# A change to a kernel

A Trainium2 kernel in raw Bass. Each change is traced through the code before it is run; then its result is given, and at the end why.

## The inputs

The reference program's inputs, by name, type and shape:

~~~text
x: float32 [50000, 128]
src: int32 [25000]
dst: int32 [25000]
edge_attr3_4x1: float32 [25000, 4, 1]
edge_attr_70: float32 [25000, 70]
L0_gnn_Wf: float32 [449, 128]
L0_gnn_bf: float32 [128]
L0_gnn_Wq: float32 [128, 128]
L0_gnn_Wk: float32 [128, 128]
L0_gnn_Wa: float32 [128, 1]
L0_gnn_Wu: float32 [128, 128]
L0_gnn_bu: float32 [128]
~~~

## The kernel

This version passes the check below. Parts that the changes do not touch are left out, as marked.

~~~python
from contextlib import ExitStack
import concourse.bass as bass
from concourse import mybir
F32 = mybir.dt.float32
F16 = mybir.dt.float16
I32 = mybir.dt.int32
ALU = mybir.AluOpType
ACT = mybir.ActivationFunctionType
N = 50000
E = 25000
D = 128
H = 4
HF = D // H
EF = 65
Q = 4
ST = Q * 128
NS = -(-E // ST)
NT = NS * Q
NP = NT * 128
HALF = NT // 2
TAIL = E - (NT - 1) * 128
ZP, ZR = 96, 11
ROWS = NS * ZP * ZR
ACT0, SP0 = 16, 8
ACT_STEPS = 4
ACT_BLOCKS = ACT0 + 3 * ACT_STEPS
assert ROWS >= N + ST
AW = D + 4
XW = D + 1
EPS = 1e-5
C = 392
M = 128 * C
ZROW = M
UR = ZROW + 8
B = 8
NB = C // B
CH = C // 2
SN = 512
SHIFT = 15
BIAS = 256
EP, EC = 125, 200
PAD_CODE = (N + BIAS) << SHIFT
PAD = 2.0 ** ((PAD_CODE >> 23) - 127) * (1 + (PAD_CODE & 0x7FFFFF) / 2.0 ** 23)
HI = 98
HG = 4
NHG = 2 * EC // HG
HR = 8
CODES = 25
R = 6
NCH = (N // 128) // R
NMAIN = NCH * R * 128
NREST = N - NMAIN
FLIPS = {k: 2 if k == 9 else 1 for k in range(1, 17)}
EARLY = [(k, j) for k in range(1, 10) for j in range(k - 1, -1, -1)]
PER_STEP = 9
TURN0 = len(EARLY) // PER_STEP
TURNS = 14
HIST0 = TURN0 + TURNS - 1
GROUPS = 4
HISTN = NHG // GROUPS
NSUM = 10
AHEAD = 9
def sort_before(k):
    return 1 + sum(FLIPS[i] + 2 * i + (2 if i >= 10 else 0) for i in range(1, k))
def sort_at(k):
    return k * (k - 1) // 2 % 2
def turn_at(q):
    k = 10 + q // 2
    n = sort_before(k) + FLIPS[k]
    if q % 2 == 0:
        return k, sort_at(k), n
    return k, (sort_at(k) + 1 + k - 9) % 2, n + 1 + 2 * (k - 9)
def build(nc, x, src, dst, e_in, ea_in, Wf, bf, Wq, Wk, Wa, Wu, bu, out):
    key_rows = nc.dram_tensor("key_rows", (NP,), I32).ap()
    agg = nc.dram_tensor("agg", (ROWS, AW), F32).ap()
    x1 = nc.dram_tensor("x1", (N, XW), F32).ap()
    edge_d = nc.dram_tensor("edge_d", (E, 8), F32).ap()
    sorted_d = nc.dram_tensor("sorted_d", (128 * SN,), F32).ap()
    row_of = nc.dram_tensor("row_of", (HI * 512,), I32).ap()
    u = [nc.dram_tensor(f"u{i}", (UR, D), F32).ap() for i in range(3)]
    total = [nc.dram_tensor(f"total{i}", (UR, D), F32).ap() for i in range(3)]
    with ExitStack() as ctx:
        def sb(name, shape, dt=F32, stage=None):
            return (stage or ctx).enter_context(nc.sbuf_tensor(name, shape, dt))
        def sem(name):
            return ctx.enter_context(nc.semaphore(name))
        psum = ctx.enter_context(nc.psum_tensor("psum", [128, 4096], F32))
# ... lines 88 to 91 left out
        after = sb("after", [128, 128])
# ... lines 93 to 98 left out
        before = sb("before", [128, Q, ST])
# ... lines 100 to 189 left out
        DECODE = HIST0 + 5
        PREFIX = HIST0 + 1 + HISTN
        with nc.Block() as block:
# ... lines 193 to 272 left out
            def _(g):
# ... lines 274 to 279 left out
                def scatter(s):
                    g.wait_ge(sc_done, s + 1)
                    g.wait_ge(r_copied, s + 1)
                    if s >= 1:
                        g.wait_ge(scat[(s - 1) % 2], ((s - 1) // 2 + 1) * 64)
                    else:
                        g.wait_ge(agg_zeroed, (ACT_BLOCKS + 4) * 16)
                        g.wait_ge(agg_cleared, (NS - ACT_BLOCKS) * 16)
                    for j in range(Q):
                        g.indirect_dma_start(agg[:, :], bass.IndirectOffsetOnAxis(
                            ap=sc_idx[:, s * Q + j:s * Q + j + 1], axis=0),
                            summed[s % NSUM][:, j, :], None, compute_op=ALU.add).then_inc(scat[s % 2], 16)
                g.wait_ge(key_set, 2)
                put_away = 0
                for s in range(NS):
                    if s >= 3:
                        g.wait_ge(turned, s - 2)
                    for j in range(Q):
                        g.indirect_dma_start(xs[s % 3][:, j, :], None, x[:, :], bass.IndirectOffsetOnAxis(
                            ap=node_idx[:, s * Q + j:s * Q + j + 1], axis=0)).then_inc(x_in[s % 3], 16)
                    if s >= AHEAD and put_away < s - 2:
                        scatter(put_away)
                        put_away += 1
                    for j in range(Q):
                        c = NT + s * Q + j
                        g.indirect_dma_start(xd[s % 3][:, j, :], None, x[:, :], bass.IndirectOffsetOnAxis(
                            ap=node_idx[:, c:c + 1], axis=0)).then_inc(x_in[s % 3], 16)
                    if s >= AHEAD and put_away <= s - 2:
                        scatter(put_away)
                        put_away += 1
# ... lines 310 to 315 left out
            def _(pe):
# ... lines 317 to 326 left out
                def add_up(s):
                    pe.wait_ge(same_set, s + 1)
                    pe.wait_ge(z_ready, s + 1)
                    if s >= 1:
                        pe.wait_ge(r_copied, s)
                    for b in range(Q):
                        for a in range(Q):
                            t = pe.matmul(r_bank[b // 2][:, b % 2 * AW:(b % 2 + 1) * AW],
                                          same[s % 2][:, a, b * 128:(b + 1) * 128], za[s % 2][:, a, :],
                                          start=(a == 0), stop=(a == Q - 1))
                    t.then_inc(r_done, 1)
                def turn(q):
                    k, a, n = turn_at(q)
                    pe.wait_ge(srt_set, n)
                    for i in range(4):
                        c = slice(i * 128, (i + 1) * 128)
                        t = pe.transpose(side[:, c], srt[a][:, c], ident[:, :])
                    t.then_inc(srt_turned, 1)
                def count(n):
                    pe.wait_ge(hi_set, n + 1)
                    pe.wait_ge(lo_set, (n + 1) * HG)
                    for i in range(HG):
                        t = pe.matmul(side[0:HI, :], hot_hi[n % HR][:, i, :], sign_lo[n % HR][:, i, :],
                                      start=(n == 0 and i == 0), stop=(n == NHG - 1 and i == HG - 1))
                    t.then_inc(counted, 1)
                for s in range(NS):
# ... lines 353 to 357 left out
                    for j in range(Q):
                        c = slice(j * 128, (j + 1) * 128)
                        pe.transpose(t_src[:, c], xs[i][:, j, :], ident[:, :])
                        pe.transpose(t_dst[:, c], xd[i][:, j, :], ident[:, :])
# ... lines 362 to 368 left out
                    for j in range(Q):
                        c = slice(j * 128, (j + 1) * 128)
                        pe.matmul(b_h[:, c], xs_t[:, c], w_src[:, 0, :], start=True, stop=False)
                        pe.matmul(b_h[:, c], xd_t[:, c], w_dst[:, :], start=False, stop=False)
# ... lines 373 to 392 left out
            def _(act):
# ... lines 394 to 399 left out
                def clear(n):
                    act.dma_start(agg[n * ZP * ZR:(n + 1) * ZP * ZR, :].rearrange("(p r) w -> p (r w)", p=ZP),
                                  zero[:, :]).then_inc(agg_zeroed, 16)
                for n in range(ACT0):
                    clear(n)
                def copy_sums(s):
                    act.wait_ge(r_done, s + 1)
                    if s >= NSUM:
                        act.wait_ge(scat[s % 2], ((s - NSUM) // 2 + 1) * 64)
                    act.copy(summed[s % NSUM][:, 0:2, :], r_bank[0][:, 0:2 * AW].rearrange("p (j w) -> p j w", j=2)
                             ).then_inc(half_copied, 1)
                    act.wait_ge(half_copied, s + 1)
                    act.copy(summed[s % NSUM][:, 2:4, :], r_bank[1][:, 0:2 * AW].rearrange("p (j w) -> p j w", j=2)
                             ).then_inc(r_copied, 1)
                def signs(s, i0, i1):
                    if not HIST0 <= s < HIST0 + HISTN:
                        return
                    for i in range(i0, i1):
                        n = (s - HIST0) * GROUPS + i // HG
                        c = n * HG + i % HG
                        if i % HG == 0 and n >= HR:
                            act.wait_ge(counted, n - HR + 1)
                        act.activation(sign_lo[n % HR][:, i % HG, :], pos[0:EP, :], ACT.Sign, bias=lo_up[:, c:c + 1]
                                       ).then_inc(lo_set, 1)
# ... lines 424 to 451 left out
            def _(v):
# ... lines 453 to 519 left out
                def compare(a, s, n):
                    v.wait_ge(srt_set, n)
                    lo, hi = (srt[a][:, :].rearrange("p (g t s) -> p g t s", t=2, s=s)[:, :, i, :] for i in range(2))
                    lo_out, hi_out = (srt[1 - a][:, :].rearrange("p (g t s) -> p g t s", t=2, s=s)[:, :, i, :]
                                      for i in range(2))
                    v.tensor_tensor(lo_out, lo, hi, ALU.min).then_inc(srt_set, 1)
                    v.tensor_tensor(hi_out, lo, hi, ALU.max).then_inc(srt_set, 1)
                def flip(k):
                    v.wait_ge(srt_set, sort_before(k))
                    t = srt[sort_at(k)]
                    if k == 1:
                        part_k = t[:, :].rearrange("p (n q s) -> p n q s", q=4, s=1)[:, :, 2:4, :]
                        v.tensor_scalar(part_k, part_k, -1.0, None, ALU.mult).then_inc(srt_set, 1)
                    elif k <= 8:
                        part_k = t[:, :].rearrange("p (n q s) -> p n q s", q=4, s=2 ** (k - 1))[:, :, 1:3, :]
                        v.tensor_scalar(part_k, part_k, -1.0, None, ALU.mult).then_inc(srt_set, 1)
                    elif k == 9:
                        v.tensor_scalar(t[:, 0:256], t[:, 0:256], sgn[:, 0:1], None, ALU.mult).then_inc(srt_set, 1)
                        v.tensor_scalar(t[:, 256:512], t[:, 256:512], sgn[:, 0:1], -1.0, ALU.mult, ALU.mult
                                        ).then_inc(srt_set, 1)
                    elif k < 16:
                        v.tensor_scalar(t[:, :], t[:, :], sgn[:, k - 10:k - 9], sgn[:, k - 9:k - 8],
                                        ALU.mult, ALU.mult).then_inc(srt_set, 1)
                    else:
                        v.tensor_scalar(t[:, :], t[:, :], sgn[:, 6:7], None, ALU.mult).then_inc(srt_set, 1)
                def sort_some(s):
# ... lines 546 to 558 left out
                    for i, j in enumerate(bits):
                        compare((1 - a + i) % 2, 2 ** j, n + 1 + 2 * i)
                    if q % 2 == 1 and k < 16:
                        flip(k + 1)
                def high_parts(s):
                    for n in range((s - HIST0) * GROUPS, (s - HIST0 + 1) * GROUPS):
                        if n >= HR:
                            v.wait_ge(counted, n - HR + 1)
                        v.tensor_tensor(hot_hi[n % HR][:, :, :],
                                        pos[0:EP, 0:HI].unsqueeze(1).to_broadcast([EP, HG, HI]),
                                        hi_f[:, n * HG:(n + 1) * HG].unsqueeze(2).to_broadcast([EP, HG, HI]),
                                        ALU.is_equal).then_inc(hi_set, 1)
                def take_counts():
                    v.wait_ge(counted, NHG)
                    v.tensor_copy(balance[:, :], side[0:HI, :]).then_inc(cnt_set, 1)
                    v.wait_ge(cnt_set, 1)
                    v.tensor_scalar(cum[:, :], balance[:, :], balance[:, 511:512], 0.5, ALU.add, ALU.mult
                                    ).then_inc(cnt_set, 1)
                    v.wait_ge(cnt_set, 2)
                    v.tensor_copy(cnt[:, 0:1], cum[:, 0:1]).then_inc(cnt_set, 1)
                    v.tensor_tensor(cnt[:, 1:512], cum[:, 1:512], cum[:, 0:511], ALU.subtract).then_inc(cnt_set, 1)
# ... lines 580 to 613 left out
                def chains():
                    v.wait_ge(key0_done, 1)
                    v.scalar_tensor_tensor(chain[:, :], side[:, 128:256], keyf[:, C - 1:C], after[:, :],
                                           ALU.is_equal, ALU.mult).then_inc(dec_set, 1)
                for s in range(NS):
                    i, par = s % 3, s % 2
                    tile = slice(s * Q, (s + 1) * Q)
                    v.wait_ge(attr_in[i], s // 3 * 16 + (48 if s == NS - 1 else 16))
                    v.tensor_scalar(mask[:, :], attr[i][:, :, 0], 8.0, None, ALU.is_lt).then_inc(mask_set, 1)
# ... lines 623 to 655 left out
                    for j in range(Q):
                        c = slice(j * 128, (j + 1) * 128)
                        v.tensor_scalar(act_f[:, c], act_f[:, c], -1.0, mask[:, j:j + 1], ALU.add, ALU.mult
                                        ).then_inc(act_set, 1)
                    v.wait_ge(act_set, s * (Q + 1) + Q + 1)
                    v.wait_ge(n_earlier, s + 1)
                    for j in range(Q):
                        c = slice(j * 128, (j + 1) * 128)
                        v.tensor_tensor_reduce(junk[:, 0, c], b_t[:, c], act_f[:, c], 1.0, 0.0, ALU.mult, ALU.add,
                                               logit[:, j:j + 1]).then_inc(logit_set, 1)
# ... lines 666 to 706 left out
        def shape(s):
            return (NREST, 1) if s == NCH else (128, R)
        def chunk(a, s, w):
            if s == NCH:
                return a[NMAIN:N, 0:w].rearrange("(p r) f -> p r f", r=1)
            v = a[0:NMAIN, 0:w].rearrange("(p c r) f -> p c r f", p=128, r=R)[:, s, :, :]
            return v
        def norm_sems(tag):
            return (*(sem(tag + n) for n in ("res_set", "stat_set", "mv_set", "log_set", "rstd_set", "shift_set",
                                             "normed_set")), [sem(f"{tag}written{i}") for i in range(2)])
        def moments(v, s, sems):
            P, RR = shape(s)
            res_set, stat_set, mv_set, log_set, rstd_set, shift_set, normed_set, written = sems
            v.wait_ge(res_set, s + 1)
            for r in range(RR):
                t = v.bn_stats(stats[0:P, r, :], res[s % 4][0:P, r, :])
            t.then_inc(stat_set, 1)
            v.wait_ge(stat_set, s + 1)
            for r in range(RR):
                t = v.bn_aggr(mv[s % 4][0:P, r, :], stats[0:P, r, :])
            t.then_inc(mv_set, 1)
        def root(act, s, sems):
            P, RR = shape(s)
            res_set, stat_set, mv_set, log_set, rstd_set, shift_set, normed_set, written = sems
            act.wait_ge(mv_set, s + 1)
            act.activation(log_v[s % 2][0:P, 0:RR], mv[s % 4][0:P, 0:RR, 1], ACT.Ln, bias=eps_t[0:P, 0:1]
                           ).then_inc(log_set, 1)
            act.wait_ge(log_set, s + 1)
            act.activation(rstd[s % 4][0:P, 0:RR], log_v[s % 2][0:P, 0:RR], ACT.Exp, scale=-0.5).then_inc(rstd_set, 1)
        def shifts(v, s, sems):
            P, RR = shape(s)
            res_set, stat_set, mv_set, log_set, rstd_set, shift_set, normed_set, written = sems
            v.wait_ge(rstd_set, s + 1)
            v.scalar_tensor_tensor(shift[s % 4][0:P, 0:RR], mv[s % 4][0:P, 0:RR, 0], -1.0, rstd[s % 4][0:P, 0:RR],
                                   ALU.mult, ALU.mult).then_inc(shift_set, 1)
        def scale(act, s, sems, rows=None):
            P, RR = shape(s)
            res_set, stat_set, mv_set, log_set, rstd_set, shift_set, normed_set, written = sems
            act.wait_ge(shift_set, s + 1)
            if s >= 2:
                act.wait_ge(written[s % 2], s // 2 * 16)
            for r in range(RR):
                t = act.activation(normed[s % 2][0:P, r, 0:D], res[s % 4][0:P, r, :], ACT.Identity,
                                   bias=shift[s % 4][0:P, r:r + 1], scale=rstd[s % 4][0:P, r:r + 1])
            if rows is None:
                t.then_inc(normed_set, 1)
            else:
                at = fin_rest[:, :] if s == NCH else rows[:, s * R:s * R + R]
                act.copy(normed[s % 2][0:P, 0:RR, D].bitcast(I32), at).then_inc(normed_set, 1)
        def put(sp, s, sems, to, w=D):
            P, RR = shape(s)
            res_set, stat_set, mv_set, log_set, rstd_set, shift_set, normed_set, written = sems
            sp.wait_ge(normed_set, s + 1)
            sp.dma_start(chunk(to, s, w), normed[s % 2][0:P, 0:RR, 0:w]).then_inc(written[s % 2], 16)
        def xcv(slot, P, RR, w):
            return xc[slot][0:P, 0:RR * w].rearrange("p (r f) -> p r f", r=RR)
        chunk_in = [sem(f"n_chunk_in{i}") for i in range(4)]
        xa_t_set, decay_set, xa_set, xa_turned, node_mm = (sem("n_" + n) for n in (
            "xa_t_set", "decay_set", "xa_set", "xa_turned", "node_mm"))
        edge_in = [sem(f"n_edge_in{i}") for i in range(2)]
        far_set, far_i_set = sem("n_far_set"), sem("n_far_i_set")
        wt_set, last_done, cont_set = sem("n_wt_set"), sem("n_last_done"), sem("n_cont_set")
        n_sems = norm_sems("n_")
        n_res, n_normed, n_written = n_sems[0], n_sems[6], n_sems[7]
        def halves(s):
            return 1 if s == NCH else 2
        def node_sync(sp):
            for s in range(NCH + 1):
                P, RR = shape(s)
                if s >= 4:
                    sp.wait_ge(n_res, s - 3)
                sp.dma_start(xcv(s % 4, P, RR, D), chunk(x, s, D)).then_inc(chunk_in[s % 4], 16)
                sp.dma_start(ag[s % 4][0:P, 0:RR, :], chunk(agg, s, AW)).then_inc(chunk_in[s % 4], 16)
                if s >= 4:
                    put(sp, s - 4, n_sems, x1, XW)
            for s in range(NCH - 3, NCH + 1):
                put(sp, s, n_sems, x1, XW)
        def node_gpsimd(g):
            for c in range(C):
                g.indirect_dma_start(edge_s[:, c, :], None, edge_d[:, :], bass.IndirectOffsetOnAxis(
                    ap=edge_id[:, c:c + 1], axis=0)).then_inc(edge_in[c // CH], 16)
            for i in range(2):
                g.wait_ge(n_written[i], (NCH + 2 - i) // 2 * 16)
        def node_scalar(act):
            act.preload_act_table_set("natural_log_exp_and_others")
            for s in range(NCH + 4):
                if s <= NCH:
                    P, RR = shape(s)
                    act.wait_ge(chunk_in[s % 4], s // 4 * 32 + 32)
                    act.activation(decay[0:P, s % 4, 0:RR], ag[s % 4][0:P, 0:RR, D], ACT.Exp, scale=-1.0
                                   ).then_inc(decay_set, 1)
                if 2 <= s <= NCH + 2:
                    root(act, s - 2, n_sems)
                if s >= 3:
                    scale(act, s - 3, n_sems, fin_idx)
                if s <= NCH:
                    act.wait_ge(xa_turned, s + 1)
                    if s >= 1:
                        act.wait_ge(node_mm, s)
                    b = 4 * (s % 2)
                    for h in range(halves(s)):
                        c = min(RR - 4 * h, 4) * 128
                        act.copy(xa_t[:, h * 512:h * 512 + c], bank[b + h][:, 0:c]).then_inc(xa_t_set, 1)
        def node_tensor(pe):
            for s in range(NCH + 1):
                P, RR = shape(s)
                b = 4 * (s % 2)
                pe.wait_ge(xa_set, s + 1)
                for r in range(RR):
                    t = pe.transpose(bank[b + r // 4][:, r % 4 * 128:r % 4 * 128 + P], xa[0:P, r, :],
                                     ident[0:P, 0:P])
                t.then_inc(xa_turned, 1)
                if s >= 2:
                    pe.wait_ge(n_res, s - 1)
                for h in range(halves(s)):
                    c = min(RR - 4 * h, 4)
                    pe.matmul(bank[b + 2 + h][0:P, 0:c * 128], first_row[:, 0:P],
                              bu4[:, 0:c, :].rearrange("p r f -> p (r f)"), start=True, stop=False)
                pe.wait_ge(xa_t_set, s * 2 + halves(s))
                for r in range(RR):
                    o = bank[b + 2 + r // 4][0:P, r % 4 * 128:r % 4 * 128 + 128]
                    t = pe.matmul(o, xa_t[:, r * 128:r * 128 + P], wu[:, :], start=False,
                                  stop=(r % 4 == 3 or r == RR - 1))
                t.then_inc(node_mm, 1)
            pe.wait_ge(wt_set, 9)
            pe.matmul(bank[0][:, 0:H], chain[:, :], e_last[:, :], start=True, stop=True).then_inc(last_done, 1)
        def node_vector(v):
            def make_xa(s):
                P, RR = shape(s)
                v.wait_ge(decay_set, s + 1)
                if s >= 1:
                    v.wait_ge(xa_turned, s)
                for r in range(RR):
                    t = v.scalar_tensor_tensor(xa[0:P, r, :], ag[s % 4][0:P, r, 0:D],
                                               decay[0:P, s % 4, r:r + 1], xcv(s % 4, P, RR, D)[:, r, :],
                                               ALU.mult, ALU.add)
                t.then_inc(xa_set, 1)
            def make_res(s):
                P, RR = shape(s)
                b = 4 * (s % 2)
                v.wait_ge(node_mm, s + 1)
                if s >= 4:
                    v.wait_ge(n_normed, s - 3)
                for h in range(halves(s)):
                    c = min(RR - 4 * h, 4)
                    t = v.tensor_tensor(res[s % 4][0:P, 4 * h:4 * h + c, :],
                                        xcv(s % 4, P, RR, D)[:, 4 * h:4 * h + c, :],
                                        bank[b + 2 + h][0:P, 0:c * 128].rearrange("p (r f) -> p r f", f=128),
                                        ALU.add)
                t.then_inc(n_res, 1)
                moments(v, s, n_sems)
            for s in range(NCH + 3):
                if s <= NCH:
                    make_xa(s)
                if s >= 2:
                    shifts(v, s - 2, n_sems)
                if 1 <= s <= NCH + 1:
                    make_res(s - 1)
            for i in range(2):
                cs = slice(i * CH, (i + 1) * CH)
                v.wait_ge(edge_in[i], CH * 16)
                v.tensor_tensor(far[:, cs], edge_s[:, cs, 0], keyf[:, cs], ALU.subtract).then_inc(far_set, 1)
                v.wait_ge(far_set, i + 1)
                v.tensor_scalar(far_i[:, cs], far[:, cs], 0.0, None, ALU.max).then_inc(far_i_set, 1)
            v.memset(cross_sum[:, :], 0.0)
            v.tensor_tensor(differ[:, :], far[:, :], keyf[:, :], ALU.not_equal).then_inc(wt_set, 1)
            for h in range(H):
                v.tensor_tensor_scan(e_sum[:, h, :], cont[:, :], edge_s[:, :, 1 + h], 0.0, ALU.mult, ALU.add
                                     ).then_inc(wt_set, 1)
            v.wait_ge(wt_set, 5)
            for h in range(H):
                v.tensor_copy(e_last[:, h:h + 1], e_sum[:, h, C - 1:C]).then_inc(wt_set, 1)
            v.wait_ge(n_res, NCH + 1)
            v.tensor_tensor(wt, edge_s[:, :, 1:1 + H], differ[:, :].unsqueeze(2).to_broadcast([128, C, H]),
                            ALU.mult).then_inc(wt_set, 1)
            v.wait_ge(last_done, 1)
            v.tensor_copy(e_carry[:, :], bank[0][:, 0:H]).then_inc(wt_set, 1)
            v.wait_ge(wt_set, 11)
            for h in range(H):
                v.scalar_tensor_tensor(e_sum[:, h, :], in_first[:, :], e_carry[:, h:h + 1], e_sum[:, h, :],
                                       ALU.mult, ALU.add).then_inc(wt_set, 1)
            v.wait_ge(wt_set, 15)
            v.scalar_tensor_tensor(e_sum[:, :, :], e_sum[:, :, :], 0.0, e_sum[:, :, :],
                                   ALU.is_equal, ALU.add).then_inc(wt_set, 1)
            v.wait_ge(wt_set, 16)
            v.reciprocal(e_sum[:, :, :], e_sum[:, :, :]).then_inc(wt_set, 1)
            v.wait_ge(wt_set, 17)
            v.tensor_copy(inv[:, :, :], e_sum[:, :, :].rearrange("p h c -> p c h"))
            v.tensor_copy(cont_in[:, :], cont[:, :]).then_inc(cont_set, 1)
            v.wait_ge(cont_set, 1)
            v.memset(cont_in[:, :].rearrange("p (b j) -> p b j", j=B)[:, :, 0], 0.0).then_inc(cont_set, 1)
            v.memset(cont_in[:, C - B // 2:C - B // 2 + 1], 0.0).then_inc(cont_set, 1)
            for h in range(H):
                v.tensor_tensor_reduce(junk[:, h, 0:C], e_sum[:, h, :], is_end[:, :], 1.0, 0.0, ALU.mult, ALU.add,
                                       inv_first[:, h:h + 1]).then_inc(wt_set, 1)
            v.wait_ge(wt_set, 21)
        gx = [sb(f"gx{i}", [128, B * XW], F32, held) for i in range(4)]
        z_all = psum[:, 0:B * D]
        goes_on = [sb(f"goes_on{i}", [128, B * D], F32, held) for i in range(2)]
        shared = bank[7].rearrange("p (j f) -> p j f", f=D)
        last_z = sb("last_z", [128, D], F32, held)
        PIECES = [(b, 0, B) for b in range(NB - 1)] + [(NB - 1, 0, B // 2), (NB - 1, B // 2, B)]
        NPC = len(PIECES)
        RUNS = 2 * NPC - 1
        us = [sb(f"us{i}", [128, B, D], F32, held) for i in range(3)]
        tp = [sb(f"tp{i}", [128, B, D], F32, held) for i in range(3)]
        tn = [sb(f"tn{i}", [128, B, D], F32, held) for i in range(3)]
        cross = sb("cross", [128, D], F32, held)
        g_in = [sem(f"h_g_in{i}") for i in range(4)]
        t_in = [sem(f"h_t_in{i}") for i in range(3)]
        u_out = [sem(f"h_u_out{i}") for i in range(3)]
        t_out = [sem(f"h_t_out{i}") for i in range(3)]
        (g_part, z_part, us_part, tn_part, u_part_out, t_part_out) = (
            sem("h_" + n) for n in ("g_part", "z_part", "us_part", "tn_part", "u_part_out", "t_part_out"))
        (z_set, run_set, us_set, shared_set, tn_set, row_kept, last_kept, carried, x_set, x_out, on_set) = (
            sem("h_" + n) for n in ("z_set", "run_set", "us_set", "shared_set", "tn_set", "row_kept",
                                    "last_kept", "carried", "x_set", "x_out", "on_set"))
        def hop(h):
            source = x1 if h == 0 else u[h - 1]
            idx = far_i if h == 0 else far_row
            width = XW if h == 0 else D
            share = (1.0, 0.5, 1.0 / 6, 1.0 / 24)[h]
            so_far = (None, u[0], total[0], total[1])[h]
            target = total[h - 1] if h else None
            done = h * NB
            t0 = (h - 1) * NB
            def slot(b, m, n):
                return n * ((NB - 1 - b % m) // m + 1) + b // m
            def rows(t, b):
                return t[0:M, :].rearrange("(p c) f -> p c f", c=C)[:, b * B:(b + 1) * B, :]
            def outs(i, n):
                return slot(i, 3, n + 1) * 16
            def by_head(t):
                return t.rearrange("p j (h f) -> p j h f", h=H)
            def per_head(w):
                return w.unsqueeze(3).to_broadcast([128, w.shape[1], H, HF])
            def half(t, i):
                return t.rearrange("p (j t) f -> p j t f", t=2)[:, :, i, :]
            def landed(b):
                n = (slot(b, 4, h) + 1) * B * 16
                return n - (h + (b == NB - 1)) * B // 2 * 16 if b % 4 == (NB - 1) % 4 else n
            def gxv(i):
                return gx[i][:, 0:B * width].rearrange("p (j f) -> p j f", j=B)
            def hop_sync(sp):
                if h == 1:
                    sp.wait_ge(x_out, 16)
                elif h:
                    for i in range(3):
                        sp.wait_ge(t_out[i], outs(i, h - 2))
                    sp.wait_ge(t_part_out, (h - 1) * 16)
                for b in range(NB + 1):
                    if h and b < NB:
                        if h > 1 or b >= 3:
                            sp.wait_ge(tn_set, (t0 + b - 2) * 2)
                        sp.dma_start(tp[b % 3][:, :, :], rows(so_far, b)).then_inc(t_in[b % 3], 16)
                    if b >= 1:
                        k = b - 1
                        cs = slice(0, B)
                        if k == NB - 1:
                            cs = slice(B // 2, B)
                            if h < 3:
                                sp.wait_ge(us_part, h + 1)
                                sp.dma_start(rows(u[h], k)[:, 0:B // 2, :], us[k % 3][:, 0:B // 2, :]
                                             ).then_inc(u_part_out, 16)
                            if h:
                                sp.wait_ge(tn_part, h)
                                sp.dma_start(rows(target, k)[:, 0:B // 2, :], tn[k % 3][:, 0:B // 2, :]
                                             ).then_inc(t_part_out, 16)
                        if h < 3:
                            sp.wait_ge(us_set, done + k + 1)
                            sp.dma_start(rows(u[h], k)[:, cs, :], us[k % 3][:, cs, :]).then_inc(u_out[k % 3], 16)
                        if h:
                            sp.wait_ge(tn_set, (t0 + k + 1) * 2)
                            sp.dma_start(rows(target, k)[:, cs, :], tn[k % 3][:, cs, :]).then_inc(t_out[k % 3], 16)
            def hop_gpsimd(g):
                if h == 1:
                    g.wait_ge(row_kept, NB)
                for b in range(NB):
                    if b >= 4:
                        g.wait_ge(z_set, done + b - 3)
                        if h == 0:
                            g.wait_ge(row_kept, b - 3)
                    for j in range(B):
                        c = b * B + j
                        if h == 0 and c % CH == 0:
                            g.wait_ge(far_i_set, c // CH + 1)
                        g.indirect_dma_start(gx[b % 4][:, j * width:(j + 1) * width], None, source[:, :],
                                             bass.IndirectOffsetOnAxis(ap=idx[:, c:c + 1], axis=0)
                                             ).then_inc(g_part if C - B <= c < C - B // 2 else g_in[b % 4], 16)
                for i in range(3):
                    if h < 3:
                        g.wait_ge(u_out[i], outs(i, h))
                    else:
                        g.wait_ge(t_out[i], outs(i, 2))
                if h < 3:
                    g.wait_ge(u_part_out, h * 16 + 16)
                else:
                    g.wait_ge(t_part_out, h * 16)
                table = u[h] if h < 3 else target
                g.wait_ge(x_set, 2 * h + 1)
                g.indirect_dma_start(table[0:M, :], bass.IndirectOffsetOnAxis(ap=first_idx[:, 0:1], axis=0),
                                     (cross if h < 3 else cross_sum)[:, :], None, compute_op=ALU.add).then_inc(x_out, 16)
                g.wait_ge(x_out, h * 16 + 16)
            def hop_tensor(pe):
                pe.wait_ge(last_kept, (h + 1) * NPC)
                pe.matmul(carry, chain[:, :], last_z[:, :], start=True, stop=True).then_inc(carried, 1)
            def summed_up(i, n):
                return n * RUNS + 1 + 2 * i
            def hop_scalar(act):
                def spread(i):
                    b, c0, c1 = PIECES[i]
                    if h == 0 and i == 0:
                        act.wait_ge(cont_set, 3)
                    if i >= 2:
                        act.wait_ge(run_set, summed_up(i - 2, h))
                    elif h:
                        act.wait_ge(run_set, summed_up(NPC - 2 + i, h - 1))
                    n = c1 - c0
                    act.copy(goes_on[i % 2][:, 0:n * D].rearrange("p (f j) -> p f j", j=n),
                             cont_in[:, b * B + c0:b * B + c1].unsqueeze(1).to_broadcast([128, D, n])
                             ).then_inc(on_set, 1)
                spread(0)
                for b in range(NB):
                    spread(b + 1)
                    if h and b < NB - 1:
                        act.wait_ge(us_set, done + b + 1)
                        for i in range(2):
                            if b or i:
                                act.wait_ge(tn_set, (t0 + b) * 2 + i)
                            act.mul(shared, half(us[b % 3][:, :, :], i), share).then_inc(shared_set, 1)
                    elif h == 0:
                        act.wait_ge(g_in[b % 4], landed(b))
                        if b == NB - 1:
                            act.wait_ge(g_part, B // 2 * 16)
                        act.copy(far_row[:, b * B:(b + 1) * B], gxv(b % 4)[:, :, D].bitcast(I32)
                                 ).then_inc(row_kept, 1)
            def hop_vector(v):
                def room_for_total(b):
                    v.wait_ge(t_in[b % 3], slot(b, 3, h - 1) * 16 + 16)
                    if h > 1 or b >= 3:
                        v.wait_ge(t_out[b % 3], slot(b, 3, h - 1) * 16)
                def add_total(b, i):
                    if i == 0:
                        room_for_total(b)
                    v.wait_ge(shared_set, ((h - 1) * (NB - 1) + b) * 2 + i + 1)
                    v.tensor_tensor(half(tn[b % 3][:, :, :], i), shared, half(tp[b % 3][:, :, :], i), ALU.add
                                    ).then_inc(tn_set, 1)
                def piece(i):
                    b, c0, c1 = PIECES[i]
                    z = z_all[:, 0:(c1 - c0) * D]
                    return b, c0, c1, z, z.rearrange("p (f j) -> p f j", j=c1 - c0)
                def weigh(i):
                    b, c0, c1, z, zf = piece(i)
                    if h or i:
                        v.wait_ge(last_kept, h * NPC + i)
                        if i == NPC - 1:
                            v.wait_ge(us_part, h + 1)
                        else:
                            v.wait_ge(us_set, done + b)
                    return v.tensor_tensor(zf.rearrange("p (h f) j -> p j h f", h=H),
                                           by_head(gxv(b % 4)[:, c0:c1, 0:D]),
                                           per_head(wt[:, b * B + c0:b * B + c1, :]), ALU.mult)
                def go_on(i):
                    b, c0, c1, z, zf = piece(i)
                    if i == 0:
                        return
                    v.wait_ge(last_kept, h * NPC + i)
                    c = b * B + c0
                    v.scalar_tensor_tensor(zf[:, :, 0], last_z[:, :], cont[:, c:c + 1], zf[:, :, 0],
                                           ALU.mult, ALU.add).then_inc(run_set, 1)
                def add_up_runs(i):
                    b, c0, c1, z, zf = piece(i)
                    if i:
                        v.wait_ge(run_set, summed_up(i, h) - 1)
                    v.wait_ge(on_set, h * NPC + i + 1)
                    v.tensor_tensor_scan(z, goes_on[i % 2][:, 0:(c1 - c0) * D], z, 0.0, ALU.mult, ALU.add
                                         ).then_inc(run_set, 1)
                def keep_last(i):
                    b, c0, c1, z, zf = piece(i)
                    v.wait_ge(run_set, summed_up(i, h))
                    v.tensor_copy(last_z[:, :], zf[:, :, c1 - c0 - 1]).then_inc(last_kept, 1)
                def divide(i):
                    b, c0, c1, z, zf = piece(i)
                    return v.tensor_tensor(by_head(us[b % 3][:, c0:c1, :]), zf.rearrange("p (h f) j -> p j h f", h=H),
                                           per_head(inv[:, b * B + c0:b * B + c1, :]), ALU.mult)
                for b in range(NB - 1):
                    v.wait_ge(g_in[b % 4], landed(b))
                    weigh(b).then_inc(z_set, 1)
                    if h and b >= 1:
                        add_total(b - 1, 0)
                    v.wait_ge(z_set, done + b + 1)
                    go_on(b)
                    if h and b >= 1:
                        add_total(b - 1, 1)
                    add_up_runs(b)
                    keep_last(b)
                    if h < 3 and b >= 3:
                        v.wait_ge(u_out[b % 3], slot(b, 3, h) * 16)
                    if h and b >= 3:
                        v.wait_ge(shared_set, ((h - 1) * (NB - 1) + b - 2) * 2)
                    divide(b).then_inc(us_set, 1)
                b, m, i = NB - 1, B // 2, NPC - 2
                v.wait_ge(g_part, (h + 1) * m * 16)
                weigh(i).then_inc(z_part, 1)
                if h:
                    add_total(b - 1, 0)
                    add_total(b - 1, 1)
                    room_for_total(b)
                v.wait_ge(z_part, h + 1)
                go_on(i)
                add_up_runs(i)
                keep_last(i)
                if h < 3:
                    v.wait_ge(u_out[b % 3], slot(b, 3, h) * 16)
                if h:
                    v.wait_ge(shared_set, ((h - 1) * (NB - 1) + b - 2) * 2)
                divide(i).then_inc(us_part, 1)
                if h:
                    v.wait_ge(us_part, h + 1)
                    v.scalar_tensor_tensor(tn[b % 3][:, 0:m, :], us[b % 3][:, 0:m, :], share, tp[b % 3][:, 0:m, :],
                                           ALU.mult, ALU.add).then_inc(tn_part, 1)
                v.wait_ge(g_in[b % 4], landed(b))
                weigh(i + 1).then_inc(z_set, 1)
                v.wait_ge(z_set, done + b + 1)
                go_on(i + 1)
                add_up_runs(i + 1)
                keep_last(i + 1)
                divide(i + 1).then_inc(us_set, 1)
                if h:
                    v.wait_ge(us_set, done + b + 1)
                    v.scalar_tensor_tensor(tn[b % 3][:, m:B, :], us[b % 3][:, m:B, :], share, tp[b % 3][:, m:B, :],
                                           ALU.mult, ALU.add).then_inc(tn_set, 2)
                v.wait_ge(carried, h + 1)
                v.tensor_tensor(cross[:, :].rearrange("p (h f) -> p h f", h=H),
                                carry.rearrange("p (h f) -> p h f", h=H),
                                inv_first[:, :].unsqueeze(2).to_broadcast([128, H, HF]), ALU.mult
                                ).then_inc(x_set, 1)
                if h:
                    v.wait_ge(x_set, 2 * h)
                    v.scalar_tensor_tensor(cross_sum[:, :], cross[:, :], share, cross_sum[:, :], ALU.mult, ALU.add
                                           ).then_inc(x_set, 1)
            return hop_sync, hop_gpsimd, hop_tensor, hop_scalar, hop_vector
        hops = [hop(h) for h in range(4)]
        o_in = [sem(f"o_in{i}") for i in range(4)]
        o_row = [sem(f"o_row{i}") for i in range(4)]
        o_sems = norm_sems("o_")
        o_res, o_normed, o_written = o_sems[0], o_sems[6], o_sems[7]
        with nc.Block() as block:
            @block.sync
            def _(sp):
                node_sync(sp)
                for hop_of in hops:
                    hop_of[0](sp)
                for s in range(NCH + 1):
                    P, RR = shape(s)
                    if s >= 4:
                        sp.wait_ge(o_res, s - 3)
                    sp.dma_start(xcv(s % 4, P, RR, XW), chunk(x1, s, XW)).then_inc(o_in[s % 4], 16)
                    if s >= 4:
                        put(sp, s - 4, o_sems, out)
                for s in range(NCH - 3, NCH + 1):
                    put(sp, s, o_sems, out)
                for i in range(2):
                    sp.wait_ge(o_written[i], (NCH + 2 - i) // 2 * 16)
            @block.gpsimd
            def _(g):
                node_gpsimd(g)
                for hop_of in hops:
                    hop_of[1](g)
                for s in range(NCH + 1):
                    P, RR = shape(s)
                    if s >= 4:
                        g.wait_ge(o_res, s - 3)
                    for r in range(RR):
                        at = fin_rest[:, :] if s == NCH else fin_idx[:, s * R + r:s * R + r + 1]
                        g.indirect_dma_start(ag[s % 4][0:P, r, 0:D], None, total[2][:, :],
                                             bass.IndirectOffsetOnAxis(ap=at, axis=0)).then_inc(o_row[s % 4], 16)
            @block.scalar
            def _(act):
                node_scalar(act)
                for hop_of in hops:
                    hop_of[3](act)
                for s in range(NCH + 2):
                    if s <= NCH:
                        root(act, s, o_sems)
                    if s >= 1:
                        scale(act, s - 1, o_sems)
            @block.vector
            def _(v):
                node_vector(v)
                for hop_of in hops:
                    hop_of[4](v)
                for s in range(NCH + 2):
                    if s <= NCH:
                        P, RR = shape(s)
                        v.wait_ge(o_in[s % 4], s // 4 * 16 + 16)
                        v.wait_ge(o_row[s % 4], (s // 4 * R + RR) * 16)
                        if s >= 4:
                            v.wait_ge(o_normed, s - 3)
                        v.scalar_tensor_tensor(res[s % 4][0:P, 0:RR, :], xcv(s % 4, P, RR, XW)[:, :, 0:D], 2.0,
                                               ag[s % 4][0:P, 0:RR, 0:D], ALU.mult, ALU.add).then_inc(o_res, 1)
                        moments(v, s, o_sems)
                    if s >= 1:
                        shifts(v, s - 1, o_sems)
            @block.tensor
            def _(pe):
                node_tensor(pe)
                for hop_of in hops:
                    hop_of[2](pe)
_INS = ['x', 'src', 'dst', 'edge_attr3_4x1', 'edge_attr_70', 'L0_gnn_Wf', 'L0_gnn_bf', 'L0_gnn_Wq', 'L0_gnn_Wk',
        'L0_gnn_Wa', 'L0_gnn_Wu', 'L0_gnn_bu']
def kernel(**inputs):
    import numpy as _np
    import concourse.bacc as _bacc
    from concourse import mybir as _mybir
    from concourse.bass_utils import run_bass_kernel_spmd as _run
    nc = _bacc.Bacc("TRN2", target_bir_lowering=False, num_devices=1)
    arrays, args = {}, []
    for name in _INS:
        a = _np.ascontiguousarray(inputs[name])
        arrays[f"in_{name}_dram"] = a
        args.append(nc.dram_tensor(f"in_{name}_dram", a.shape, _mybir.dt.from_np(a.dtype), kind="ExternalInput").ap())
    args.append(nc.dram_tensor("out_0_dram", (N, D), _mybir.dt.float32, kind="ExternalOutput").ap())
    build(nc, *args)
    r = _run(nc, [arrays], core_ids=[0])
    return r.results[0]["out_0_dram"]
~~~

## The check

Each version is built for the chip and then run in the instruction-level simulator with its race detector on. The run must end, and the outputs must be finite and agree with the reference within bounds. A version can fail by a data race, a semaphore race, a deadlock, NaN or inf, wrong values, a read of memory that it has not written, or a refusal by the build. The simulator fills memory that was never written with NaN and refuses most reads of bytes that still belong to an earlier tile.

## Change 1, to the kernel above

~~~diff
--- before.py
+++ after.py
@@ -930,6 +930,7 @@
             target = total[h - 1] if h else None
             done = h * NB
             t0 = (h - 1) * NB
+            rows_first = h in (1, 2)
             def slot(b, m, n):
                 return n * ((NB - 1 - b % m) // m + 1) + b // m
             def rows(t, b):
@@ -947,6 +948,9 @@
                 return n - (h + (b == NB - 1)) * B // 2 * 16 if b % 4 == (NB - 1) % 4 else n
             def gxv(i):
                 return gx[i][:, 0:B * width].rearrange("p (j f) -> p j f", j=B)
+            def put_total(sp, k, cs):
+                sp.wait_ge(tn_set, (t0 + k + 1) * 2)
+                sp.dma_start(rows(target, k)[:, cs, :], tn[k % 3][:, cs, :]).then_inc(t_out[k % 3], 16)
             def hop_sync(sp):
                 if h == 1:
                     sp.wait_ge(x_out, 16)
@@ -968,16 +972,20 @@
                                 sp.wait_ge(us_part, h + 1)
                                 sp.dma_start(rows(u[h], k)[:, 0:B // 2, :], us[k % 3][:, 0:B // 2, :]
                                              ).then_inc(u_part_out, 16)
-                            if h:
+                            if h and not rows_first:
                                 sp.wait_ge(tn_part, h)
                                 sp.dma_start(rows(target, k)[:, 0:B // 2, :], tn[k % 3][:, 0:B // 2, :]
                                              ).then_inc(t_part_out, 16)
                         if h < 3:
                             sp.wait_ge(us_set, done + k + 1)
                             sp.dma_start(rows(u[h], k)[:, cs, :], us[k % 3][:, cs, :]).then_inc(u_out[k % 3], 16)
-                        if h:
-                            sp.wait_ge(tn_set, (t0 + k + 1) * 2)
-                            sp.dma_start(rows(target, k)[:, cs, :], tn[k % 3][:, cs, :]).then_inc(t_out[k % 3], 16)
+                        if h and not (rows_first and k == NB - 2):
+                            if rows_first and k == NB - 1:
+                                put_total(sp, k - 1, slice(0, B))
+                                sp.wait_ge(tn_part, h)
+                                sp.dma_start(rows(target, k)[:, 0:B // 2, :], tn[k % 3][:, 0:B // 2, :]
+                                             ).then_inc(t_part_out, 16)
+                            put_total(sp, k, cs)
             def hop_gpsimd(g):
                 if h == 1:
                     g.wait_ge(row_kept, NB)
@@ -1108,7 +1116,7 @@
                 b, m, i = NB - 1, B // 2, NPC - 2
                 v.wait_ge(g_part, (h + 1) * m * 16)
                 weigh(i).then_inc(z_part, 1)
-                if h:
+                if h and not rows_first:
                     add_total(b - 1, 0)
                     add_total(b - 1, 1)
                     room_for_total(b)
@@ -1121,10 +1129,16 @@
                 if h:
                     v.wait_ge(shared_set, ((h - 1) * (NB - 1) + b - 2) * 2)
                 divide(i).then_inc(us_part, 1)
-                if h:
+                def first_total():
                     v.wait_ge(us_part, h + 1)
                     v.scalar_tensor_tensor(tn[b % 3][:, 0:m, :], us[b % 3][:, 0:m, :], share, tp[b % 3][:, 0:m, :],
                                            ALU.mult, ALU.add).then_inc(tn_part, 1)
+                def second_total():
+                    v.wait_ge(us_set, done + b + 1)
+                    v.scalar_tensor_tensor(tn[b % 3][:, m:B, :], us[b % 3][:, m:B, :], share, tp[b % 3][:, m:B, :],
+                                           ALU.mult, ALU.add).then_inc(tn_set, 2)
+                if h and not rows_first:
+                    first_total()
                 v.wait_ge(g_in[b % 4], landed(b))
                 weigh(i + 1).then_inc(z_set, 1)
                 v.wait_ge(z_set, done + b + 1)
@@ -1132,10 +1146,12 @@
                 add_up_runs(i + 1)
                 keep_last(i + 1)
                 divide(i + 1).then_inc(us_set, 1)
-                if h:
-                    v.wait_ge(us_set, done + b + 1)
-                    v.scalar_tensor_tensor(tn[b % 3][:, m:B, :], us[b % 3][:, m:B, :], share, tp[b % 3][:, m:B, :],
-                                           ALU.mult, ALU.add).then_inc(tn_set, 2)
+                if rows_first:
+                    add_total(b - 1, 0)
+                    add_total(b - 1, 1)
+                    room_for_total(b)
+                elif h:
+                    second_total()
                 v.wait_ge(carried, h + 1)
                 v.tensor_tensor(cross[:, :].rearrange("p (h f) -> p h f", h=H),
                                 carry.rearrange("p (h f) -> p h f", h=H),
@@ -1145,6 +1161,9 @@
                     v.wait_ge(x_set, 2 * h)
                     v.scalar_tensor_tensor(cross_sum[:, :], cross[:, :], share, cross_sum[:, :], ALU.mult, ALU.add
                                            ).then_inc(x_set, 1)
+                if rows_first:
+                    first_total()
+                    second_total()
             return hop_sync, hop_gpsimd, hop_tensor, hop_scalar, hop_vector
         hops = [hop(h) for h in range(4)]
         o_in = [sem(f"o_in{i}") for i in range(4)]
~~~

### Trace

1. The diff, hunk by hunk.
- Hunk 1 adds `rows_first = h in (1, 2)`.
- Hunk 2 adds `put_total`, the old wait on `tn_set` plus the store of `tn` to `target`, incrementing `t_out[k % 3]`.
- Hunk 3 (`hop_sync`), for h = 1, 2: the store of batch NB-2 and the `tn_part` store move behind the last `u` store.
- Hunk 4 (`hop_vector`): `add_total(b - 1, 0/1)` and `room_for_total(b)` leave their place after `weigh(i)`.
- Hunk 5 wraps the two last total computations as `first_total` and `second_total`.
- Hunk 6 puts the `add_total` pair and `room_for_total` after `divide(i + 1)`.
- Hunk 7 puts `first_total()` and `second_total()` after the `cross_sum` update.
- Touched: `tn`, `tp`, `us`, `shared` (bank 7), `carry`, semaphores `tn_set`, `tn_part`, `us_part`, `us_set`, `shared_set`, `t_in`, `t_out`, `t_part_out`, `x_set`.

2. Constants. NB = 49, NPC = 50, b = 48, m = 4, i = 48. Batches 47 and 48 use slots 2 and 0. For h = 1: t0 = 0, done = 49. For h = 2: t0 = 49, done = 98. Hops 0 and 3 emit the old streams, since `rows_first` is false there.

3. Do the counts change? For h = 1, `add_total` gives `tn_set` 2 per batch for batches 0..47 (96) and `second_total` adds 2 (98). The new vector order is 95, 96, then 98, the same sequence as before. `tn_part` gets one increment per hop. `t_out[2]` gets batches 2..47 (16 stores), `t_out[0]` gets 0..48 (17 stores); `outs(2, 0)` = slot(2, 3, 1)·16 = 16·16 and `outs(0, 0)` = 17·16. Totals agree with the waits.

4. Can the sync and vector streams wait on each other? Sync, h = 1. At loop b = 48 it waits `tn_set` ≥ (0 + 48 − 2)·2 = 92 (batch 45 added), loads `tp[0]`, then for k = 47 waits `us_set` ≥ 97 and stores `u`; the total store is skipped. At loop b = 49, k = 48: `us_part` ≥ 2, store; `us_set` ≥ 98, store; `put_total(47)` waits `tn_set` ≥ 96; `tn_part` ≥ 1; `put_total(48)` waits 98. Vector before `divide(48)` waits `u_out[0]` ≥ slot(48, 3, 1)·16 = 33·16, that is batch 45's store, issued at loop b = 46. `add_total(47, 0)` waits `t_in[2]` ≥ 16·16 (load at loop b = 47) and `t_out[2]` ≥ 15·16 (batch 44's store, loop b = 45). `room_for_total(48)` waits `t_in[0]` ≥ 17·16 (loop b = 48) and `t_out[0]` ≥ 16·16 (batch 45, loop b = 46). Each is issued before sync blocks on anything the vector tail produces, so no cycle forms.

5. Scalar against vector on `shared`. At b = 47, i = 0 scalar waits `us_set` ≥ 97 and `tn_set` ≥ 94, multiplies, and `shared_set` becomes 95. For i = 1 it waits `tn_set` ≥ 95, now given after `divide(49)`. Does vector need scalar in between? `add_up_runs(48)` needs `on_set` ≥ 99: `spread(48)` comes before the multiplies of b = 47. `add_up_runs(49)` needs `on_set` ≥ 100, from `spread(49)`, issued at b = 48 of `for b in range(NB): spread(b + 1)`.

6. Following that one. Scalar's program order at the tail is `spread(48)`, `mul` (47, i = 0), `act.wait_ge(tn_set, (t0 + b) * 2 + i)` = 95, `mul` (47, i = 1), then at b = 48 `spread(49)`. A `wait_ge` holds the stream, so `spread(49)` is issued only after `tn_set` reaches 95. The `on_set` count: hop 0 gives `spread(0)` to `spread(49)`, 50 increments; in hop 1 `spread(i)` is increment 50 + i + 1, so `spread(49)` is number 100.

7. Vector's new order at the tail, h = 1: `weigh(48)`, `go_on(48)`, `add_up_runs(48)`, `keep_last(48)`, `divide(48)`, `weigh(49)`, `go_on(49)`, `add_up_runs(i + 1)` with `v.wait_ge(on_set, h * NPC + i + 1)` = 50 + 49 + 1 = 100. At this point the last `add_total` executed was (46, 1) in loop b = 47, so `tn_set` = 47·2 = 94. The increment to 95 comes from `add_total(b - 1, 0)`, which hunk 6 places after `divide(i + 1)`, behind this wait. Only vector increments `tn_set` and only scalar increments `on_set`. Vector waits for `on_set` ≥ 100 with the value at 99; scalar waits for `tn_set` ≥ 95 with the value at 94. In the old order both `add_total(47, ·)` calls stood right after `weigh(48)`, which released scalar before `on_set` 100 was needed. The cycle depends on no timing. Step 4's finding holds for the sync–vector pair only.

8. Does another `spread` fill the count? After `spread(49)` of hop 1 come only the calls of hops 2 and 3, later in the same scalar stream. `hop_scalar` is untouched by the diff, so nothing supplies increment 100 early.

9. Is any race met before the stall? The removed block took these waits with it: `t_in[2]`, `t_out[2]`, `shared_set` 95 and 96, `t_in[0]`, `t_out[0]`. The instructions now running without them:
- `divide(48)` writes `us[0][:, 0:4]`; its readers were batch 45's store (`u_out[0]` wait kept) and batch 45's `act.mul`, covered by `shared_set` ≥ (0 + 46)·2 = 92.
- `divide(49)` lies beyond the stall.
- `weigh`, `go_on`, `add_up_runs` use `z_all` = `psum[:, 0:1024]`, banks 0 and 1; scalar's `mul` writes `shared`, named `bank[7]`. The definition of `bank` is left out.
- `weigh(49)` follows `last_kept` ≥ 99 and `us_part` ≥ 2, which order it after `keep_last(48)` and `divide(48)`.
- Sync's early `u` store of the first half waits `us_part` ≥ 2.
None is unordered.

10. Remaining places, never reached. `carry` is defined in omitted lines, so its bank relative to `shared` is not judged; the matmul needs `last_kept` ≥ 100, which follows the stalled scan. `first_total` after the `cross_sum` update would have `t_in[0]` and `t_out[0]` from `room_for_total(48)`. The sync tail stops at `us_set` ≥ 98 and gpsimd at the `u_out` waits. No new operand, shape or allocation appears: the two `scalar_tensor_tensor` calls are the old ones on SBUF tiles, so the build has no new operand to refuse.

11. Weighing. Hop 0 runs as before. In hop 1 the loop through batch 47 and piece 48 run with their ordering intact, then vector blocks on `on_set` ≥ 100 while scalar blocks on `tn_set` ≥ 95, and `spread(49)` sits behind that scalar wait. This holds on every schedule, and no race was found ahead of it. The forecast is a deadlock at the end of hop 1.

Verdict before the run: it deadlocks (chance of passing: 2 in 100).

### Result

The version deadlocked.

~~~text
DeadlockException: Deadlock detected!
simulate(): machine quiescent with 27 timeline(s) still parked — deadlock:
  core 0 I-10173: parked on SemWait { wait: SyncWait { sync_type: semaphore, id: 212, ant_name: Some("h_us_set"), wait_mode: sem_ge_imm, wait_value: Some(98), wait_reg: None }, receive_overhead_ns: 0 }
  core 0 I-14628: parked on SemWait { wait: SyncWait { sync_type: semaphore, id: 198, ant_name: Some("h_u_out0"), wait_mode: sem_ge_imm, wait_value: Some(544), wait_reg: None }, receive_overhead_ns: 8 }
  core 0 I-20111: parked on SemWait { wait: SyncWait { sync_type: semaphore, id: 214, ant_name: Some("h_tn_set"), wait_mode: sem_ge_imm, wait_value: Some(95), wait_reg: None }, receive_overhead_ns: 8 }
  core 0 I-25156: parked on SemWait { wait: SyncWait { sync_type: semaphore, id: 220, ant_name: Some("h_on_set"), wait_mode: sem_ge_imm, wait_value: Some(100), wait_reg: None }, receive_overhead_ns: 7 }
[cut]
~~~

## Trying a fix

Steps 6 and 7 found this fault. The parked waits `h_on_set` 100 and `h_tn_set` 95 are their vector and scalar waits; `h_us_set` 98 and `h_u_out0` 544 follow behind. The repair issues `spread(NB)` before batch 47's multiplies, keeping the totals late. The message is cut.

~~~diff
--- before.py
+++ after.py
@@ -1036,5 +1036,8 @@
                 spread(0)
                 for b in range(NB):
-                    spread(b + 1)
+                    if b < NB - 1 or not rows_first:
+                        spread(b + 1)
+                    if rows_first and b == NB - 2:
+                        spread(NB)
                     if h and b < NB - 1:
                         act.wait_ge(us_set, done + b + 1)
~~~

`spread(49)` needs only piece 47's scan, which vector reaches without batch 47's multiplies, so `on_set` 100 arrives and `add_total(47, 0)` later gives `tn_set` 95. Each hop still has 50 spreads, and `goes_on[1]` keeps its `run_set` wait. Hop 2 has the same tail. The new risk is `carry`, whose definition is left out: its matmul may now overlap late use of `bank[7]`. A separate bank is likely, so a pass is favoured. Chance of passing: 85 in 100.

The patched version passed the check.

The pass confirms that `spread(NB)`, issued before batch 47's multiplies, frees both streams in hops 1 and 2, on the simulator only, as the patched version was not run on a chip. It cures the fault and keeps the late totals. The early call makes those multiplies wait for nothing new from another engine, since `us_set` already puts them after piece 47's scan. The forecast guessed at the left-out `carry`; the run reported no clash there. The lines that place `carry` are not printed, so whether it has a bank apart from `shared` cannot be read here.

## Why change 1 failed

The rule comes from the code: a `wait_ge` holds all that its stream issues later, so two streams stall when the increment that each one waits for sits behind the other's wait. In the passing kernel `add_total(b - 1, 0)` followed `weigh(i)` and released scalar in time.

A chip would hang too (not run): the Trainium skill, "Debugging Trainium Hangs", lists unsatisfiable semaphore waits as a cause of hangs.

The trace in hindsight. Step 7 decided it, built on steps 5 and 6, and these hold. Step 10's stops for sync and gpsimd match the message as well. Steps 9 and 10 met left-out lines, the definitions of `bank` and `carry`; step 9 took `shared` and `z_all` as separate banks from the name `bank[7]`. The failing run reported no race before the stall, and the patched version, with the same vector tail, passed, which settles those doubts for the simulator only. The trace named no second fault, and the runs showed none.

To carry over. When an increment is moved later in one engine's stream in raw Bass, find every engine that waits for that value, list what it issues after the wait, and check that the first engine needs none of it, directly or through a third engine, before the new position.
